# A change to a kernel

A Trainium2 kernel in raw Bass for eight cores. Each change is traced through the code before it is run; then its result is given, and at the end why.

## The inputs

The reference program's inputs, by name, type and shape, before any split over the cores:

~~~text
dense_ctx: float32 [1024, 16]
ids: int32 [1024, 39]
tbl_0: float32 [1000, 32]
tbl_1: float32 [1250, 32]
tbl_2: float32 [1000, 32]
tbl_3: float32 [1250, 32]
tbl_4: float32 [1000, 32]
tbl_5: float32 [1250, 32]
tbl_6: float32 [12500, 32]
tbl_7: float32 [1000, 32]
tbl_8: float32 [12500, 32]
tbl_9: float32 [12500, 32]
tbl_10: float32 [12500, 32]
tbl_11: float32 [125000, 32]
tbl_12: float32 [1250, 32]
tbl_13: float32 [1000, 32]
tbl_14: float32 [12500, 32]
tbl_15: float32 [125000, 32]
tbl_16: float32 [1250, 32]
tbl_17: float32 [1250, 32]
tbl_18: float32 [125000, 32]
tbl_19: float32 [12500, 32]
tbl_20: float32 [125000, 32]
tbl_21: float32 [125000, 32]
tbl_22: float32 [12500, 32]
tbl_23: float32 [12500, 32]
tbl_24: float32 [1250, 32]
tbl_25: float32 [1000, 32]
tbl_26: float32 [125000, 32]
tbl_27: float32 [12500, 32]
tbl_28: float32 [12500, 32]
tbl_29: float32 [12500, 32]
tbl_30: float32 [1000, 32]
tbl_31: float32 [1250, 32]
tbl_32: float32 [1000, 32]
tbl_33: float32 [1000, 32]
tbl_34: float32 [12500, 32]
tbl_35: float32 [1250, 32]
tbl_36: float32 [12500, 32]
tbl_37: float32 [1250, 32]
tbl_38: float32 [12500, 32]
W_top1: float32 [208, 512]
b_top1: float32 [512]
W_top2: float32 [512, 256]
b_top2: float32 [256]
W_top3: float32 [256, 1]
L0_rec_W1: float32 [1521, 128]
L0_rec_W2: float32 [2496, 128]
~~~

## The kernel

This version passes the check below.

~~~python
from contextlib import ExitStack
import numpy as np
import concourse.bass as bass
from concourse import mybir
from concourse.alu_op_type import AluOpType as ALU
F32 = mybir.dt.float32
BF16 = mybir.dt.bfloat16
U16 = mybir.dt.uint16
ACT = mybir.ActivationFunctionType
CORES = 8
B_ALL, F, D = 1024, 39, 32
B = B_ALL // CORES
K1, K2 = 128, 128
H = K1 // 2
DENSE = 16
TOP1, TOP2 = 512, 256
P = 128
Q = P // D
R = 4
BLOCK = Q * R
NBLK = B // BLOCK
NB = R * P
A = P // BLOCK
GATHERS = -(-F // A)
FPAD = GATHERS * A
PARTS = 3
PF = PARTS * FPAD
GROUPS = 3
GF = GROUPS * F
SHIFTS = [4, 3]
RIGHTS = len(SHIFTS)
LEFTS = max(SHIFTS)
CHUNKS = sum(SHIFTS)
PLANES = LEFTS + RIGHTS + 2
HALF = NB // 2
QF = Q * F
GRAM = H + F
DIAGS = 3
RUNS = 2
RRUN = R // RUNS
I2 = -(-F // 2)
KEPT_STEPS = I2
SIDE = RRUN * Q
M1, M2 = TOP1 // P, TOP2 // P
ONE = 0x3F80
ZERO_STEPS = KEPT_STEPS // GATHERS
AHEAD = 1
PIECES = [(0, GATHERS - 1), (GATHERS - 1, GATHERS)]
LAST = NBLK - 1
SPARE = FPAD - 1
MOVED = F - (GATHERS - 1) * A
assert MOVED == NBLK - 1 and SPARE == F
def partners(s):
    return sum(s < n for n in SHIFTS)
def chunk(s, p):
    return (2 * p + s) if s < 2 else (5, 6)[p] if s == 2 else 4
STEPS = [((0, 1), 0), ((0, 1), 1), ((3, 2), 0), ((2,), 1)]
LEFT_BANK = {0: 2, 1: 3, 3: 0, 2: 1}
def pair_fields(p, s):
    g, i = np.divmod(np.arange(GF), F)
    return (i + s) % F, (i + CHUNKS * g + sum(SHIFTS[:p + 1]) - 1) % F
def kept_places():
    return [(H * (i % 2), i // 2, i) for i in range(F)]
def one_hot():
    out = np.zeros((P, PLANES, P), np.uint16)
    arrays = [(np.arange(P) + s) % F for s in range(LEFTS)] + [pair_fields(p, 0)[1] for p in range(RIGHTS)]
    for n, field in enumerate(arrays):
        for part in range(PARTS):
            out[part * FPAD + field, n, np.arange(len(field))] = ONE
    out[np.arange(P), LEFTS + RIGHTS, np.arange(P)] = ONE
    out[np.arange(P), LEFTS + RIGHTS + 1, 2 * (np.arange(P) // D) + 1] = ONE
    return out
def dlrm_tower(nc, ids, table, one_hot_bits, identity, w1_pairs, w1_mirrored, w1_kept, w1_kept_mirrored,
               w2, w_top1, b_top1, w_top2, b_top2, w_top3, dense_t, out):
    with ExitStack() as ctx:
        def sb(name, shape, dt=F32):
            return ctx.enter_context(nc.sbuf_tensor(name, shape, dt))
        def pb(name, shape):
            return ctx.enter_context(nc.psum_tensor(name, shape, F32))
        def sem(name):
            return ctx.enter_context(nc.semaphore(name))
        ids_raw = sb("ids_raw", [P, NBLK + 1, GATHERS], mybir.dt.int32)
        idx = sb("idx", [P, NBLK, GATHERS], mybir.dt.int32)
        rows = sb("rows", [P, NBLK, GATHERS, D])
        xh = sb("xh", [P, NBLK, R, H + PF])
        xt = sb("xt", [PF, 2, NB], BF16)
        right = sb("right", [P, RIGHTS, NB])
        prod = sb("prod", [GF, 2, CHUNKS, NB])
        h1t = sb("h1t", [P, 2, HALF])
        xdiag = sb("xdiag", [P, DIAGS, R, Q, F])
        gh = sb("gh", [P, I2, NBLK, RUNS, SIDE])
        gx = sb("gx", [P, KEPT_STEPS, NBLK, RUNS, SIDE])
        bits = sb("bits", [P, PLANES, P], U16)
        ident = sb("ident", [P, P])
        w1s = sb("w1s", [GF, CHUNKS, H])
        w2s = sb("w2s", [P, I2, K2])
        w1k = sb("w1k", [P, KEPT_STEPS, K1 - H])
        w1k_a = sb("w1k_a", [P, KEPT_STEPS, K1 - H])
        w1k_b = sb("w1k_b", [P, KEPT_STEPS, K1 - H])
        wt1a = sb("wt1a", [K2, TOP1])
        wt1b = sb("wt1b", [H + DENSE, TOP1])
        wt2 = sb("wt2", [P, M1, TOP2])
        wt3 = sb("wt3", [P, M2])
        bt1 = sb("bt1", [P, M1])
        bt2 = sb("bt2", [P, M2])
        z2 = sb("z2", [K2, B])
        z1 = sb("z1", [H + DENSE, B])
        t1 = sb("t1", [P, M1, B])
        t2 = sb("t2", [P, M2, B])
        y = sb("y", [1, B])
        w1a = sb("w1a", [GF, CHUNKS, H])
        w1b = sb("w1b", [GF, CHUNKS, H])
        ps_pairs = pb("ps_pairs", [P, LEFTS, NB])
        ps_turn = pb("ps_turn", [P, NB])
        ps_tail = pb("ps_tail", [P, 1 + RUNS, NB])
        ps_xt = ps_turn[:].bitcast(BF16)[0:PF, 0:NB]
        high = xh[:].bitcast(BF16)[:, :, :, 2 * H + 1::2]
        picks = bits[:].bitcast(BF16)
        ident_b = picks[:, LEFTS + RIGHTS, :]
        own = bits[:, LEFTS + RIGHTS + 1, 0:2 * Q].bitcast(F32)
        NBANKS = LEFTS
        def main_of(n):
            return ps_tail[:, RUNS * (n % 2)]
        def gram_of(n):
            return ps_tail[:, n % 2:n % 2 + RUNS, 0:RRUN * QF].rearrange("j b (e i) -> j i b e", e=SIDE)
        ids_in = sem("ids_in")
        bits_in = sem("bits_in")
        w1_in = sem("w1_in")
        ident_in = sem("ident_in")
        weights_in = sem("weights_in")
        idx_ready = sem("idx_ready")
        idx_moved = sem("idx_moved")
        spare_zeroed = sem("spare_zeroed")
        gathered = [[sem(f"gathered{n}_{piece}") for piece in range(len(PIECES))] for n in range(NBLK)]
        out_done = sem("out_done")
        w1_added = sem("w1_added")
        w1_ready = sem("w1_ready")
        gx_zeroed = sem("gx_zeroed")
        w1k_ready = sem("w1k_ready")
        x_turned = sem("x_turned")
        rest_ready = sem("rest_ready")
        parts_ready = sem("parts_ready")
        xt_in_psum = sem("xt_in_psum")
        xt_ready = sem("xt_ready")
        diag_ready = sem("diag_ready")
        right_in_psum = sem("right_in_psum")
        right_ready = sem("right_ready")
        left_in_psum = sem("left_in_psum")
        prod_ready = sem("prod_ready")
        prod_used = sem("prod_used")
        h1t_ready = sem("h1t_ready")
        h1_turned = sem("h1_turned")
        h1_ready = sem("h1_ready")
        gram_full = sem("gram_full")
        gh_ready = sem("gh_ready")
        gx_ready = sem("gx_ready")
        bank_full = sem("bank_full")
        bank_read = sem("bank_read")
        block = ctx.enter_context(nc.Block())
        order = ([("sum2",), ("kept",)] + [("top1", m) for m in range(M1)] + [("top2", m) for m in range(M2)]
                 + [("top3", 0)])
        use = {what: n for n, what in enumerate(order)}
        bank = {what: ps_pairs[:, n % NBANKS] for what, n in use.items()}
        bank["kept",] = main_of(NBLK)
        fifth = [slice(n * I2 // 5, (n + 1) * I2 // 5) for n in range(5)]
        weights = ([(w1k_a[:, 0:10], w1_kept[:, 0:10]), (w1k_b[:, 0:10], w1_kept_mirrored[:, 0:10]),
                    (w1k_a[:, 10:], w1_kept[:, 10:]), (w1k_b[:, 10:], w1_kept_mirrored[:, 10:])]
                   + [(w2s[:, at], w2[:, at]) for at in fifth]
                   + [(wt1b[0:H], w_top1[0:H]), (wt1b[H:], w_top1[H + K2:]), (z1[H:], dense_t), (bt1[:], b_top1),
                      (bt2[:], b_top2), (wt3[:], w_top3), (wt1a[:], w_top1[H:H + K2]), (wt2[:, 0:2], w_top2[:, 0:2]),
                      (wt2[:, 2:], w_top2[:, 2:])])
        W_ALL = 16 * len(weights)
        FIRST, PER_BLOCK = 3, 2
        @block.sync
        def _(sp):
            sp.dma_start(ids_raw[:], ids).then_inc(ids_in, 16)
            sp.dma_start(bits[:], one_hot_bits).then_inc(bits_in, 16)
            sp.wait_ge(idx_ready, 1)
            for k in range(MOVED):
                sp.dma_start(idx[A - 1::A, k, GATHERS - 1:], idx[k::A, LAST, GATHERS - 1:]).then_inc(idx_moved, 16)
            sp.dma_start(w1a[:], w1_pairs).then_inc(w1_in, 16)
            sp.dma_start(w1b[:], w1_mirrored).then_inc(w1_in, 16)
            sp.dma_start(ident[:], identity).then_inc(ident_in, 16)
            sp.wait_ge(x_turned, len(PIECES))
            for dst, src in weights[:FIRST]:
                sp.dma_start(dst, src).then_inc(weights_in, 16)
            for n in range(NBLK):
                sp.wait_ge(right_ready, RIGHTS * n + 1)
                for dst, src in weights[FIRST + PER_BLOCK * n:FIRST + PER_BLOCK * (n + 1)]:
                    sp.dma_start(dst, src).then_inc(weights_in, 16)
        @block.gpsimd
        def _(pool):
            def gather(n, g):
                piece = next(k for k, (first, end) in enumerate(PIECES) if first <= g < end)
                nc.gpsimd.indirect_dma_start(
                    rows[:, n, g, :], None, table,
                    bass.IndirectOffsetOnAxis(ap=idx[:, n, g:g + 1], axis=0)).then_inc(gathered[n][piece], 16)
            def make_diag(n, q):
                if q == 0:
                    if n == 0:
                        pool.wait_ge(bits_in, 16)
                    if n >= DIAGS:
                        pool.wait_ge(gram_full, n - DIAGS + 1)
                    pool.wait_ge(x_turned, len(PIECES) * (n + 1))
                nc.gpsimd.tensor_scalar(xdiag[:, n % DIAGS, :, q, :], xh[:, n, :, H:GRAM], own[:, q:q + 1], None,
                                        op0=ALU.mult).then_inc(diag_ready, 1)
            def zero_gx(k):
                nc.gpsimd.memset(gx[:, k * ZERO_STEPS:(k + 1) * ZERO_STEPS], 0.0).then_inc(gx_zeroed, 1)
            pool.wait_ge(idx_ready, 1)
            for n in range(NBLK):
                for g in range(GATHERS - 1 if n == LAST else GATHERS):
                    if n == 1:
                        zero_gx(g)
                    if n == 0 and g == GATHERS - 1:
                        nc.gpsimd.memset(xh[:, LAST, :, H + SPARE:H + FPAD], 0.0).then_inc(spare_zeroed, 1)
                        pool.wait_ge(idx_moved, 16 * MOVED)
                    gather(n, g)
                if n >= AHEAD:
                    for q in range(Q):
                        make_diag(n - AHEAD, q)
            for n in range(NBLK - AHEAD, NBLK):
                for q in range(Q):
                    make_diag(n, q)
        @block.vector
        def _(dve):
            dve.wait_ge(ids_in, 16)
            nc.vector.tensor_tensor(idx[:], ids_raw[:, 0:NBLK], ids_raw[:, NBLK:].broadcast_to([P, NBLK, GATHERS]),
                                    ALU.add).then_inc(idx_ready, 1)
            dve.wait_ge(w1_in, 32)
            nc.vector.tensor_tensor(w1s[:], w1a[:], w1b[:], ALU.add).then_inc(w1_added, 1)
            dve.wait_ge(w1_added, 1)
            same = chunk(SHIFTS[0] - 1, 0)
            nc.vector.tensor_copy(w1s[0:F, same, :], w1a[0:F, same, :]).then_inc(w1_ready, 1)
            def x_part(n, part, piece):
                first, end = PIECES[piece]
                return slice(H + part * FPAD + first * A, H + part * FPAD + end * A)
            def high_half(n, part, piece):
                at = x_part(n, part, piece)
                return high[:, n, :, at.start - H:at.stop - H]
            def turn(n, piece):
                first, end = PIECES[piece]
                dve.wait_ge(gathered[n][piece], 16 * (end - first))
                nc.vector.transpose(xh[:, n, :, x_part(n, 0, piece)].rearrange("p r (g a) -> p g r a", a=A),
                                    rows[:, n, first:end].rearrange("p g (r a) -> p g r a", a=A)).then_inc(x_turned, 1)
            def split_once(n, piece, turned):
                dve.wait_ge(x_turned, turned)
                nc.vector.tensor_tensor(xh[:, n, :, x_part(n, 1, piece)], xh[:, n, :, x_part(n, 0, piece)],
                                        high_half(n, 0, piece), ALU.subtract).then_inc(rest_ready, 1)
            def split_twice(n, piece, turned):
                dve.wait_ge(rest_ready, turned)
                nc.vector.tensor_tensor(xh[:, n, :, x_part(n, 2, piece)], xh[:, n, :, x_part(n, 1, piece)],
                                        high_half(n, 1, piece), ALU.subtract).then_inc(parts_ready, 1)
            def bring(n):
                if n < LAST:
                    for piece in range(len(PIECES)):
                        turn(n, piece)
                        split_once(n, piece, len(PIECES) * n + piece + 1)
                        split_twice(n, piece, len(PIECES) * n + piece + 1)
                else:
                    turn(n, 0)
                    split_once(n, 0, len(PIECES) * (n + 1))
                    split_twice(n, 0, len(PIECES) * (n + 1))
            def bring_moved():
                dve.wait_ge(spare_zeroed, 1)
                dve.wait_ge(x_turned, len(PIECES) * LAST)
                nc.vector.tensor_copy(xh[:, LAST, :, H + F - MOVED:H + F],
                                      xh[:, 0:MOVED, :, H + SPARE].rearrange("p n r -> p r n")).then_inc(x_turned, 1)
                split_once(LAST, 1, len(PIECES) * LAST + 1)
                split_twice(LAST, 1, len(PIECES) * LAST + 1)
            def products(n, step):
                lefts, p = STEPS[step]
                if step < 2:
                    dve.wait_ge(right_ready, RIGHTS * n + step + 1)
                if step % 2 == 0:
                    dve.wait_ge(left_in_psum, LEFTS * n + 2 * (step // 2 + 1))
                if n >= 2:
                    dve.wait_ge(prod_used, len(STEPS) * (n - 2) + step + 1)
                first, count = chunk(lefts[0], p), len(lefts)
                bank0 = LEFT_BANK[lefts[0]]
                nc.vector.tensor_tensor(prod[:, n % 2, first:first + count, :], ps_pairs[0:GF, bank0:bank0 + count, :],
                                        right[0:GF, p].unsqueeze(1).broadcast_to([GF, count, NB]),
                                        ALU.mult).then_inc(prod_ready, 1)
            bring(0)
            for n in range(NBLK):
                for step in range(len(STEPS) - 1):
                    products(n, step)
                if n + 1 < NBLK:
                    bring(n + 1)
                products(n, len(STEPS) - 1)
                if n == LAST - 2:
                    bring_moved()
            dve.wait_ge(weights_in, W_ALL)
            nc.vector.tensor_tensor(w1k[:], w1k_a[:], w1k_b[:], ALU.add).then_inc(w1k_ready, 1)
            dve.wait_ge(gram_full, NBLK)
            dve.wait_ge(gh_ready, NBLK)
            for odd in range(2):
                steps = len(range(odd, F, 2))
                last = nc.vector.tensor_copy(gx[odd * H:odd * H + F, 0:steps, NBLK - 1],
                                             gram_of(NBLK - 1)[H:GRAM, odd::2])
            last.then_inc(gx_ready, 1)
        @block.scalar
        def _(act):
            def move_xt(n):
                act.wait_ge(xt_in_psum, n + 1)
                if n >= 2:
                    act.wait_ge(left_in_psum, LEFTS * (n - 1))
                nc.scalar.copy(xt[:, n % 2], ps_xt).then_inc(xt_ready, 1)
            def move_right(n, p):
                act.wait_ge(right_in_psum, RIGHTS * n + p + 1)
                nc.scalar.copy(right[0:GF, p], ps_pairs[0:GF, p]).then_inc(right_ready, 1)
            def move_h1t(n):
                act.wait_ge(prod_used, len(STEPS) * (n + 1))
                if n >= 2:
                    act.wait_ge(h1_turned, n - 1)
                nc.scalar.copy(h1t[:, n % 2, :], main_of(n)[:, 0:HALF]).then_inc(h1t_ready, 1)
            def move_h1(n):
                act.wait_ge(h1_turned, n + 1)
                dst = xh[:, n, :, 0:H].rearrange("p (b r) k -> p r b k", b=2)
                nc.scalar.copy(dst, main_of(n)[:, HALF:NB].rearrange("p (r b k) -> p r b k", r=R // 2, b=2))\
                  .then_inc(h1_ready, 1)
            def move_gh(n):
                act.wait_ge(gram_full, n + 1)
                for odd in range(2):
                    steps = len(range(odd, F, 2))
                    last = nc.scalar.copy(gh[odd * H:(odd + 1) * H, 0:steps, n], gram_of(n)[0:H, odd::2])
                last.then_inc(gh_ready, 1)
            def move_gx(n):
                if n == 0:
                    act.wait_ge(gx_zeroed, GATHERS)
                act.wait_ge(gram_full, n + 1)
                for odd in range(2):
                    steps = len(range(odd, F, 2))
                    last = nc.scalar.copy(gx[odd * H:odd * H + F, 0:steps, n], gram_of(n)[H:GRAM, odd::2])
                last.then_inc(gx_ready, 1)
            for n in range(NBLK + 1):
                if n < NBLK:
                    move_xt(n)
                if n >= 1:
                    move_h1t(n - 1)
                if n < NBLK:
                    move_right(n, 0)
                    move_right(n, 1)
                if n >= 1:
                    move_h1(n - 1)
                    move_gh(n - 1)
                if 1 <= n < NBLK:
                    move_gx(n - 1)
            def in_order(dst):
                return dst.rearrange("k (n q r) -> k n r q", q=Q, r=R)
            def as_summed(src):
                return src.rearrange("k (n r q) -> k n r q", q=Q, r=R)
            act.wait_ge(bank_full, use["sum2",] + 1)
            nc.scalar.copy(in_order(z2[:]), as_summed(bank["sum2",][:, 0:B])).then_inc(bank_read, 1)
            act.wait_ge(bank_full, use["kept",] + 1)
            for half in range(2):
                last = nc.scalar.copy(in_order(z1[0:K1 - H, half * B // 2:(half + 1) * B // 2]),
                                      as_summed(bank["kept",][half * H:(half + 1) * H, 0:B // 2]))
            last.then_inc(bank_read, 1)
            act.wait_ge(weights_in, W_ALL)
            for stage, count, dst, bias in (("top1", M1, t1, bt1), ("top2", M2, t2, bt2)):
                for m in range(count):
                    act.wait_ge(bank_full, use[stage, m] + 1)
                    nc.scalar.activation(dst[:, m, :], bank[stage, m][:, 0:B], ACT.Relu,
                                         bias=bias[:, m:m + 1]).then_inc(bank_read, 1)
            last = use["top3", 0]
            act.wait_ge(bank_full, last + 1)
            nc.scalar.copy(y[:], bank["top3", 0][0:1, 0:B]).then_inc(bank_read, 1)
            act.wait_ge(bank_read, last + 1)
            act.dma_start(out.rearrange("b o -> o b"), y[:]).then_inc(out_done, 16)
            act.wait_ge(out_done, 16)
        @block.tensor
        def _(pe):
            def turn_x(n):
                pe.wait_ge(parts_ready, len(PIECES) * (n + 1))
                if n >= 1:
                    pe.wait_ge(xt_ready, n)
                for r in range(R):
                    last = nc.tensor.transpose(ps_xt[:, r * P:(r + 1) * P], high[:, n, r], ident_b)
                last.then_inc(xt_in_psum, 1)
            def spread_right(n, p):
                if n >= 1:
                    pe.wait_ge(prod_ready, len(STEPS) * (n - 1) + 3 + p)
                nc.tensor.matmul(ps_pairs[:, p, :], picks[0:PF, LEFTS + p, :], xt[:, n % 2, :], start=True, stop=True)\
                  .then_inc(right_in_psum, 1)
            def spread_left(n, s):
                if s < 2:
                    if n >= 1:
                        pe.wait_ge(prod_ready, len(STEPS) * (n - 1) + 2)
                else:
                    pe.wait_ge(right_ready, RIGHTS * n + LEFT_BANK[s] + 1)
                nc.tensor.matmul(ps_pairs[:, LEFT_BANK[s], :], picks[0:PF, s, :], xt[:, n % 2, :], start=True, stop=True)\
                  .then_inc(left_in_psum, 1)
            def spread(n):
                pe.wait_ge(xt_ready, n + 1)
                spread_right(n, 0)
                spread_left(n, 0)
                spread_left(n, 1)
                spread_right(n, 1)
            def contract(n, s):
                if n == 0 and s == 0:
                    pe.wait_ge(w1_ready, 1)
                if n >= 2 and s == 0:
                    pe.wait_ge(gh_ready, n - 1)
                    pe.wait_ge(gx_ready, n - 1)
                pe.wait_ge(prod_ready, len(STEPS) * n + s + 1)
                for c in sorted(chunk(t, STEPS[s][1]) for t in STEPS[s][0]):
                    for half in range(2):
                        last = nc.tensor.matmul(main_of(n)[half * H:(half + 1) * H, 0:HALF], w1s[:, c, :],
                                                prod[:, n % 2, c, half * HALF:(half + 1) * HALF],
                                                start=(c == 0), stop=(c == CHUNKS - 1))
                last.then_inc(prod_used, 1)
            def turn_h1(n):
                if n == 0:
                    pe.wait_ge(ident_in, 16)
                pe.wait_ge(h1t_ready, n + 1)
                for r in range(R // 2):
                    at = slice(r * P, (r + 1) * P)
                    last = nc.tensor.transpose(main_of(n)[:, HALF:NB][:, at], h1t[:, n % 2, at], ident[:])
                last.then_inc(h1_turned, 1)
            def grams(n):
                pe.wait_ge(h1_ready, n + 1)
                pe.wait_ge(diag_ready, Q * (n + 1))
                if n >= 1:
                    pe.wait_ge(gh_ready, n)
                    pe.wait_ge(gx_ready, n)
                for k in range(RUNS):
                    for i in range(RRUN):
                        r = k * RRUN + i
                        last = nc.tensor.matmul(ps_tail[0:GRAM, n % 2 + k, i * QF:(i + 1) * QF], xh[:, n, r, 0:GRAM],
                                                xdiag[:, n % DIAGS, r].rearrange("p q i -> p (q i)"),
                                                start=True, stop=True)
                last.then_inc(gram_full, 1)
            def sum2():
                pe.wait_ge(weights_in, W_ALL)
                pe.wait_ge(gh_ready, NBLK)
                for n in range(I2):
                    of = slice(0, P if 2 * n + 1 < F else H)
                    last = nc.tensor.matmul(bank["sum2",][:, 0:B], w2s[of, n, :],
                                            gh[of, n].rearrange("k j b e -> k (j b e)"),
                                            start=(n == 0), stop=(n == I2 - 1))
                last.then_inc(bank_full, 1)
            def kept():
                pe.wait_ge(w1k_ready, 1)
                pe.wait_ge(gx_ready, NBLK)
                for n in range(KEPT_STEPS):
                    of = slice(0, F if n == KEPT_STEPS - 1 else H + F)
                    for half in range(2):
                        last = nc.tensor.matmul(bank["kept",][half * H:(half + 1) * H, 0:B // 2], w1k[of, n, :],
                                                gx[of, n, half * NBLK // 2:(half + 1) * NBLK // 2]
                                                .rearrange("k j b e -> k (j b e)"),
                                                start=(n == 0), stop=(n == KEPT_STEPS - 1))
                last.then_inc(bank_full, 1)
            def top(stage, outputs, operands):
                for k, (x, weight, made_by) in enumerate(operands):
                    pe.wait_ge(bank_read, use[made_by] + 1)
                    for m in outputs:
                        c = use[stage, m]
                        if k == 0 and c - NBANKS >= 0:
                            pe.wait_ge(bank_read, c - NBANKS + 1)
                        w = weight(m)
                        last = nc.tensor.matmul(bank[stage, m][0:w.shape[-1], 0:B], w, x[:],
                                                start=(k == 0), stop=(k == len(operands) - 1))
                        if k == len(operands) - 1:
                            last.then_inc(bank_full, 1)
            pe.wait_ge(bits_in, 16)
            for n in range(NBLK + 1):
                if n < NBLK:
                    turn_x(n)
                if n >= 1:
                    contract(n - 1, len(STEPS) - 1)
                if n < NBLK:
                    spread(n)
                if n >= 1:
                    turn_h1(n - 1)
                if n < NBLK:
                    spread_left(n, 3)
                    spread_left(n, 2)
                if n >= 1:
                    grams(n - 1)
                if n < NBLK:
                    for step in range(len(STEPS) - 1):
                        contract(n, step)
            sum2()
            kept()
            top("top1", range(M1), [(z2, lambda m: wt1a[:, m * P:(m + 1) * P], ("sum2",)),
                                    (z1, lambda m: wt1b[:, m * P:(m + 1) * P], ("kept",))])
            top("top2", range(M2), [(t1[:, k], lambda m, k=k: wt2[:, k, m * P:(m + 1) * P], ("top1", k))
                                    for k in range(M1)])
            top("top3", range(1), [(t2[:, k], lambda m, k=k: wt3[:, k:k + 1], ("top2", k)) for k in range(M2)])
def kernel(**inputs):
    from concourse import bacc
    from concourse.bass_utils import run_bass_kernel_spmd
    nc = bacc.Bacc("TRN2", target_bir_lowering=False, num_devices=1)
    per_core = [{} for _ in range(CORES)]
    def give(name, a, split=False):
        whole = None if split else np.ascontiguousarray(a)
        for core, arrays in enumerate(per_core):
            arrays[name] = np.ascontiguousarray(a[core]) if split else whole
        a = per_core[0][name]
        return nc.dram_tensor(name, a.shape, mybir.dt.from_np(a.dtype), kind="ExternalInput").ap()
    tables = [np.asarray(inputs[f"tbl_{f}"]) for f in range(F)]
    fields = np.minimum(np.arange(FPAD), F - 1)
    ids = np.asarray(inputs["ids"])[:, fields].reshape(CORES, NBLK, Q, R, GATHERS, A)
    ids = ids.transpose(0, 2, 3, 5, 1, 4).reshape(CORES, P, NBLK, GATHERS)
    start = np.concatenate([[0], np.cumsum([len(t) for t in tables])]).astype(np.int32)[fields]
    start = np.tile(start.reshape(GATHERS, A).T, (BLOCK, 1))
    ids = np.concatenate([ids, np.broadcast_to(start[None, :, None], (CORES, P, 1, GATHERS))], axis=2)
    w1 = np.asarray(inputs["L0_rec_W1"]).reshape(F, F, K1)
    forward = np.zeros((GF, CHUNKS, H), w1.dtype)
    mirrored = np.zeros((GF, CHUNKS, H), w1.dtype)
    for p in range(RIGHTS):
        for s in range(SHIFTS[p]):
            i, j = pair_fields(p, s)
            forward[:, chunk(s, p)], mirrored[:, chunk(s, p)] = w1[i, j, 0:H], w1[j, i, 0:H]
    forward[(GROUPS - 1) * F:, chunk(0, RIGHTS - 1)] = 0
    mirrored[(GROUPS - 1) * F:, chunk(0, RIGHTS - 1)] = 0
    w2 = np.asarray(inputs["L0_rec_W2"]).reshape(F, H, K2)
    w2_rows = np.zeros((P, I2, K2), w2.dtype)
    for odd in range(2):
        steps = len(range(odd, F, 2))
        w2_rows[odd * H:(odd + 1) * H, :steps] = w2[odd::2].transpose(1, 0, 2)
    kept = np.zeros((2, P, KEPT_STEPS, K1 - H), w1.dtype)
    for at, n, i in kept_places():
        kept[0, at:at + i + 1, n] = w1[i, :i + 1, H:]
        kept[1, at:at + i, n] = w1[:i, i, H:]
    out = nc.dram_tensor("out", (B, 1), F32, kind="ExternalOutput").ap()
    dlrm_tower(
        nc, give("ids", ids, split=True), give("table", np.concatenate(tables)),
        give("one_hot", one_hot()), give("identity", np.eye(P, dtype=np.float32)),
        give("w1_pairs", forward), give("w1_mirrored", mirrored),
        give("w1_kept", kept[0]), give("w1_kept_mirrored", kept[1]), give("w2", w2_rows),
        give("w_top1", np.asarray(inputs["W_top1"])),
        give("b_top1", np.asarray(inputs["b_top1"]).reshape(M1, P).T),
        give("w_top2", np.asarray(inputs["W_top2"]).reshape(M1, P, TOP2).transpose(1, 0, 2)),
        give("b_top2", np.asarray(inputs["b_top2"]).reshape(M2, P).T),
        give("w_top3", np.asarray(inputs["W_top3"]).reshape(M2, P).T),
        give("dense_t", np.asarray(inputs["dense_ctx"]).reshape(CORES, B, DENSE).transpose(0, 2, 1), split=True), out)
    results = run_bass_kernel_spmd(nc, per_core, core_ids=list(range(CORES))).results
    return np.concatenate([results[core]["out"] for core in range(CORES)], axis=0)
~~~

## The check

Each version is built for the chip and then run in the instruction-level simulator with its race detector on. The run must end, and the outputs must be finite and agree with the reference within bounds. A version can fail by a data race, a semaphore race, a deadlock, NaN or inf, wrong values, a read of memory that it has not written, or a refusal by the build. The simulator fills memory that was never written with NaN and refuses most reads of bytes that still belong to an earlier tile.

## Change 1, to the kernel above

~~~diff
--- before.py
+++ after.py
@@ -47,6 +47,7 @@
 AHEAD = 1
 PIECES = [(0, GATHERS - 1), (GATHERS - 1, GATHERS)]
 LAST = NBLK - 1
+WEIGHTS_ADDED = 3
 SPARE = FPAD - 1
 MOVED = F - (GATHERS - 1) * A
 assert MOVED == NBLK - 1 and SPARE == F
@@ -136,7 +137,12 @@
         w1_added = sem("w1_added")
         w1_ready = sem("w1_ready")
         gx_zeroed = sem("gx_zeroed")
+        w1k_in = sem("w1k_in")
         w1k_ready = sem("w1k_ready")
+        late_h1t_ready = sem("late_h1t_ready")
+        late_h1_ready = sem("late_h1_ready")
+        late_gh_ready = sem("late_gh_ready")
+        late_gx_ready = sem("late_gx_ready")
         x_turned = sem("x_turned")
         rest_ready = sem("rest_ready")
         parts_ready = sem("parts_ready")
@@ -169,8 +175,9 @@
                    + [(wt1b[0:H], w_top1[0:H]), (wt1b[H:], w_top1[H + K2:]), (z1[H:], dense_t), (bt1[:], b_top1),
                       (bt2[:], b_top2), (wt3[:], w_top3), (wt1a[:], w_top1[H:H + K2]), (wt2[:, 0:2], w_top2[:, 0:2]),
                       (wt2[:, 2:], w_top2[:, 2:])])
-        W_ALL = 16 * len(weights)
-        FIRST, PER_BLOCK = 3, 2
+        KEPT_LOADS = 4
+        W_ALL = 16 * (len(weights) - KEPT_LOADS)
+        FIRST, PER_BLOCK = 4, 2
         @block.sync
         def _(sp):
             sp.dma_start(ids_raw[:], ids).then_inc(ids_in, 16)
@@ -182,8 +189,8 @@
             sp.dma_start(w1b[:], w1_mirrored).then_inc(w1_in, 16)
             sp.dma_start(ident[:], identity).then_inc(ident_in, 16)
             sp.wait_ge(x_turned, len(PIECES))
-            for dst, src in weights[:FIRST]:
-                sp.dma_start(dst, src).then_inc(weights_in, 16)
+            for dst, src in weights[:KEPT_LOADS]:
+                sp.dma_start(dst, src).then_inc(w1k_in, 16)
             for n in range(NBLK):
                 sp.wait_ge(right_ready, RIGHTS * n + 1)
                 for dst, src in weights[FIRST + PER_BLOCK * n:FIRST + PER_BLOCK * (n + 1)]:
@@ -289,15 +296,19 @@
                 products(n, len(STEPS) - 1)
                 if n == LAST - 2:
                     bring_moved()
-            dve.wait_ge(weights_in, W_ALL)
-            nc.vector.tensor_tensor(w1k[:], w1k_a[:], w1k_b[:], ALU.add).then_inc(w1k_ready, 1)
+                if n == WEIGHTS_ADDED:
+                    dve.wait_ge(w1k_in, 16 * KEPT_LOADS)
+                    nc.vector.tensor_tensor(w1k[:], w1k_a[:], w1k_b[:], ALU.add).then_inc(w1k_ready, 1)
+            dve.wait_ge(prod_used, len(STEPS) * NBLK)
+            nc.vector.tensor_copy(h1t[:, LAST % 2, P:], main_of(LAST)[:, P:2 * P]).then_inc(late_h1t_ready, 1)
+            dve.wait_ge(h1_turned, LAST + 2)
+            nc.vector.tensor_copy(xh[:, LAST, 1::2, 0:H],
+                                  main_of(LAST)[:, HALF + P:NB].rearrange("p (b k) -> p b k", b=2))\
+              .then_inc(late_h1_ready, 1)
             dve.wait_ge(gram_full, NBLK)
-            dve.wait_ge(gh_ready, NBLK)
-            for odd in range(2):
-                steps = len(range(odd, F, 2))
-                last = nc.vector.tensor_copy(gx[odd * H:odd * H + F, 0:steps, NBLK - 1],
-                                             gram_of(NBLK - 1)[H:GRAM, odd::2])
-            last.then_inc(gx_ready, 1)
+            odd_steps = len(range(1, F, 2))
+            nc.vector.tensor_copy(gh[H:2 * H, 0:odd_steps, LAST], gram_of(LAST)[0:H, 1::2]).then_inc(late_gh_ready, 1)
+            nc.vector.tensor_copy(gx[H:H + F, 0:odd_steps, LAST], gram_of(LAST)[H:GRAM, 1::2]).then_inc(late_gx_ready, 1)
         @block.scalar
         def _(act):
             def move_xt(n):
@@ -312,15 +323,20 @@
                 act.wait_ge(prod_used, len(STEPS) * (n + 1))
                 if n >= 2:
                     act.wait_ge(h1_turned, n - 1)
-                nc.scalar.copy(h1t[:, n % 2, :], main_of(n)[:, 0:HALF]).then_inc(h1t_ready, 1)
+                own_part = HALF if n < LAST else P
+                nc.scalar.copy(h1t[:, n % 2, 0:own_part], main_of(n)[:, 0:own_part]).then_inc(h1t_ready, 1)
             def move_h1(n):
                 act.wait_ge(h1_turned, n + 1)
-                dst = xh[:, n, :, 0:H].rearrange("p (b r) k -> p r b k", b=2)
-                nc.scalar.copy(dst, main_of(n)[:, HALF:NB].rearrange("p (r b k) -> p r b k", r=R // 2, b=2))\
-                  .then_inc(h1_ready, 1)
+                if n < LAST:
+                    dst = xh[:, n, :, 0:H].rearrange("p (b r) k -> p r b k", b=2)
+                    nc.scalar.copy(dst, main_of(n)[:, HALF:NB].rearrange("p (r b k) -> p r b k", r=R // 2, b=2))\
+                      .then_inc(h1_ready, 1)
+                else:
+                    nc.scalar.copy(xh[:, n, 0::2, 0:H], main_of(n)[:, HALF:HALF + P].rearrange("p (b k) -> p b k", b=2))\
+                      .then_inc(h1_ready, 1)
             def move_gh(n):
                 act.wait_ge(gram_full, n + 1)
-                for odd in range(2):
+                for odd in range(2 if n < LAST else 1):
                     steps = len(range(odd, F, 2))
                     last = nc.scalar.copy(gh[odd * H:(odd + 1) * H, 0:steps, n], gram_of(n)[0:H, odd::2])
                 last.then_inc(gh_ready, 1)
@@ -328,7 +344,7 @@
                 if n == 0:
                     act.wait_ge(gx_zeroed, GATHERS)
                 act.wait_ge(gram_full, n + 1)
-                for odd in range(2):
+                for odd in range(2 if n < LAST else 1):
                     steps = len(range(odd, F, 2))
                     last = nc.scalar.copy(gx[odd * H:odd * H + F, 0:steps, n], gram_of(n)[H:GRAM, odd::2])
                 last.then_inc(gx_ready, 1)
@@ -343,7 +359,7 @@
                 if n >= 1:
                     move_h1(n - 1)
                     move_gh(n - 1)
-                if 1 <= n < NBLK:
+                if n >= 1:
                     move_gx(n - 1)
             def in_order(dst):
                 return dst.rearrange("k (n q r) -> k n r q", q=Q, r=R)
@@ -415,10 +431,15 @@
                 pe.wait_ge(h1t_ready, n + 1)
                 for r in range(R // 2):
                     at = slice(r * P, (r + 1) * P)
+                    if n == LAST and r == 1:
+                        last.then_inc(h1_turned, 1)
+                        pe.wait_ge(late_h1t_ready, 1)
                     last = nc.tensor.transpose(main_of(n)[:, HALF:NB][:, at], h1t[:, n % 2, at], ident[:])
                 last.then_inc(h1_turned, 1)
             def grams(n):
                 pe.wait_ge(h1_ready, n + 1)
+                if n == LAST:
+                    pe.wait_ge(late_h1_ready, 1)
                 pe.wait_ge(diag_ready, Q * (n + 1))
                 if n >= 1:
                     pe.wait_ge(gh_ready, n)
@@ -433,6 +454,7 @@
             def sum2():
                 pe.wait_ge(weights_in, W_ALL)
                 pe.wait_ge(gh_ready, NBLK)
+                pe.wait_ge(late_gh_ready, 1)
                 for n in range(I2):
                     of = slice(0, P if 2 * n + 1 < F else H)
                     last = nc.tensor.matmul(bank["sum2",][:, 0:B], w2s[of, n, :],
@@ -442,6 +464,7 @@
             def kept():
                 pe.wait_ge(w1k_ready, 1)
                 pe.wait_ge(gx_ready, NBLK)
+                pe.wait_ge(late_gx_ready, 1)
                 for n in range(KEPT_STEPS):
                     of = slice(0, F if n == KEPT_STEPS - 1 else H + F)
                     for half in range(2):
~~~

### Trace

1. The hunks in order.
- `WEIGHTS_ADDED = 3` is new.
- Five semaphores are new: `w1k_in`, `late_h1t_ready`, `late_h1_ready`, `late_gh_ready`, `late_gx_ready`.
- `W_ALL` loses the four kept loads, and `FIRST` goes from 3 to 4.
- SP sends the first four loads to `w1k_in`.
- The Vector engine forms `w1k` inside the loop. After the loop it takes half of `h1t`, half of `xh`'s h1 columns, and the odd halves of `gh` and `gx` for block 7.
- The Scalar copies for block 7 shrink to the other halves, and `move_gx(7)` now runs there.
- PE increments `h1_turned` twice in block 7, and waits on the late semaphores in `turn_h1`, `grams`, `sum2` and `kept`.

2. Weight loads. The list has 4 + 5 + 9 = 18 entries. SP issues entries 0..3 on `w1k_in` (64 in all). Blocks 0..7 then issue `weights[4+2n:6+2n]`: 4,5 at n=0, 10,11 at n=3, 16,17 at n=6, and nothing at n=7. That is 14 loads, so `weights_in` ends at 224 = `W_ALL`. None is dropped or doubled.

3. The `w1k` add. At n=3 the wait is `dve.wait_ge(w1k_in, 16 * KEPT_LOADS)`, the full count of all four DMAs, so partial completions cannot satisfy it. SP issues these loads after `x_turned` >= 2, which `bring(0)` supplies, so no cycle forms. PE reads `w1k` only after `w1k_ready`. The removed Vector wait on `weights_in` guarded only this add. PE and Scalar keep their own waits for the other weights.

4. `h1_turned` values. Blocks 0..6 give 7. In block 7 the r=0 transpose gives 8 and the r=1 transpose gives 9. Scalar `move_h1(7)` waits for 8 and the Vector engine waits for `LAST + 2` = 9. All increments come from PE, whose matmuls complete in program order, so each value has one meaning.

5. Is there a deadlock at the tail? `contract(7,3)` brings `prod_used` to 32. Scalar then gives `h1t_ready` 8 and Vector gives `late_h1t_ready`. PE transposes r=0, then r=1. Scalar gives `h1_ready` 8, Vector gives `late_h1_ready`, and `grams(7)` runs. It needs `gh_ready` and `gx_ready` >= 7, which Scalar gave in iteration 7 (n=6: `gx_ready` 7 arrives with `move_gx(6)`). Then `gram_full` is 8, and `gh_ready`, `gx_ready` and both late semaphores follow. The chain has no loop.

6. Shapes and mapping. The old destination `(b r)` with b=2 sends r'=0 to tiles 0,2 and r'=1 to tiles 1,3. The new `0::2` from columns 256:384 and `1::2` from 384:512 match, each [128, 2, 64]. For `gh` and `gx`, `1::2` of 39 gives 19 steps, and both sides are [64 or 39, 19, 2, 8]. Scalar covers the 20 even steps. Together every old byte is written.

7. Could the Vector write `h1t[:, 1, P:]` overtake PE's read of it in `turn_h1(5)`? The wait is for `prod_used` 32, set by `contract(7,3)`, issued two iterations after `turn_h1(5)`. PE matmuls complete in order, so that read is finished. The write of `gx[..., 7]` against the Pool's zeroing is ordered through `gram_full` 8, PE's wait on `gx_ready` 7, and Scalar's wait on `gx_zeroed`.

8. PSUM at the h1t copies. `main_of(7)` is `ps_tail[:, 2]`, one 2 KiB bank. Scalar waits for `prod_used` 32 and reads columns 0:128 on all partitions. Vector waits for the same 32 and reads columns 128:256 of the same bank. Does anything order the two? Scalar signals `h1t_ready`, which Vector never waits for, and `late_h1t_ready` is awaited only by PE. The Trainium skill's PSUM page says two engines on one bank and quadrant collide even when both read and even at disjoint columns. No line separates these two.

9. PE in the same bank. The r=0 transpose waits only for `h1t_ready` 8 and writes columns 256:384 of bank 2. `late_h1t_ready` is awaited only before r=1, so Vector may still be reading columns 128:256. Next, the r=1 transpose writes 384:512 after `late_h1t_ready`, while Scalar's `move_h1(7)`, released at `h1_turned` 8, reads 256:384. `h1_ready` is awaited only in `grams`. These are PE writes against reads in one bank and the same quadrants, unordered in both directions. Bytes do not overlap, so values would be right if only bytes counted.

10. Gram copies. `gram_of(7)` covers banks 1 and 2. Scalar reads even steps after `gram_full` 8. Vector reads odd steps after the same count, and `dve.wait_ge(gh_ready, NBLK)`, which kept Vector off until Scalar's gh copies were complete, is gone. The gh reads share partitions 0:64 and both banks; the gx reads share 64:103. This is another unordered pair. In the old code the last `gx` copy was on Vector, and Scalar had nothing in these banks after `gh_ready` 8, so the pair was separate.

11. Other banks. `sum2` uses `ps_pairs` bank 0, whose last reader is Vector's step 2 in block 7, ordered before. `kept` writes `ps_tail[:, 0]`, apart from banks 1 and 2. In the loop, `grams(n)` still waits for the earlier `gh` and `gx`.

12. Legality of the new operands. The Vector copies take one PSUM input and write fp32 to SBUF, with start partitions 0 or 64. SBUF does not grow beyond before. Nothing is refused here.

13. Weighing. Arithmetic, counts, coverage and byte-level ordering all close. What stays open is bank 2 of `ps_tail` in block 7: first Scalar against Vector behind the same `prod_used` value, then the r=0 transpose against Vector's read, then r=1 against Scalar's read, then the gram reads. The first pair starts from one semaphore value, so overlap is nearly certain. The forecast is a PSUM bank conflict reported as a race. The doubt is that the ranges are disjoint in bytes, and a detector that looks at bytes only would let the version through.

Verdict before the run: it fails with a data race (chance of passing: 37 in 100).

### Result

The version failed with a data race.

~~~text
PsumBankConflict: PSUM bank conflict (core 0): Activation READ(ps_tail) and the earlier DVE READ(ps_tail) both use PSUM bank 7, partitions 0-31, and nothing orders them: the earlier instruction is DVE instruction #85 and engine Activation is only synchronized with DVE instructions through #84.
Prior Instruction I-461 : DVE TensorCopy wait:S[prod_used]>=32 out=[dt.float32@h1t_set+384:[[512, 128], [1, 128]]] in=[dt.float32@ps_tail_set+1152:[[1536, 128], [1, 128]]]  update:S[late_h1t_ready]++1
Current Instruction I-601 : ACT TensorCopy wait:S[h1_turned]>=6 out=[dt.float32@h1t_set+256:[[512, 128], [1, 128]]] in=[dt.float32@ps_tail_set+1024:[[1536, 128], [1, 128]]]  update:S[h1t_ready]++1
~~~

## Trying a fix

Step 8 found it: DVE I-461 reads columns 128:256 and Activation I-601 columns 0:128 of `ps_tail` bank 2, the message's bank 7, unordered behind `prod_used` 32. Steps 9 and 10 hold too. Splitting by partitions, 0:64 against 64:128, separates the readers; PE must await both.

~~~diff
--- before.py
+++ after.py
@@ -142,6 +142,4 @@
         late_h1t_ready = sem("late_h1t_ready")
         late_h1_ready = sem("late_h1_ready")
-        late_gh_ready = sem("late_gh_ready")
-        late_gx_ready = sem("late_gx_ready")
         x_turned = sem("x_turned")
         rest_ready = sem("rest_ready")
@@ -301,13 +299,14 @@
                     nc.vector.tensor_tensor(w1k[:], w1k_a[:], w1k_b[:], ALU.add).then_inc(w1k_ready, 1)
             dve.wait_ge(prod_used, len(STEPS) * NBLK)
-            nc.vector.tensor_copy(h1t[:, LAST % 2, P:], main_of(LAST)[:, P:2 * P]).then_inc(late_h1t_ready, 1)
-            dve.wait_ge(h1_turned, LAST + 2)
-            nc.vector.tensor_copy(xh[:, LAST, 1::2, 0:H],
-                                  main_of(LAST)[:, HALF + P:NB].rearrange("p (b k) -> p b k", b=2))\
+            nc.vector.tensor_copy(h1t[H:P, LAST % 2, :], main_of(LAST)[H:P, 0:HALF]).then_inc(late_h1t_ready, 1)
+            dve.wait_ge(h1_turned, LAST + 1)
+            nc.vector.tensor_copy(xh[H:P, LAST, :, 0:H].rearrange("p (b r) k -> p r b k", b=2),
+                                  main_of(LAST)[H:P, HALF:NB].rearrange("p (r b k) -> p r b k", r=R // 2, b=2))\
               .then_inc(late_h1_ready, 1)
             dve.wait_ge(gram_full, NBLK)
-            odd_steps = len(range(1, F, 2))
-            nc.vector.tensor_copy(gh[H:2 * H, 0:odd_steps, LAST], gram_of(LAST)[0:H, 1::2]).then_inc(late_gh_ready, 1)
-            nc.vector.tensor_copy(gx[H:H + F, 0:odd_steps, LAST], gram_of(LAST)[H:GRAM, 1::2]).then_inc(late_gx_ready, 1)
+            for odd in range(2):
+                steps = len(range(odd, F, 2))
+                last = nc.vector.tensor_copy(gx[odd * H:odd * H + F, 0:steps, LAST], gram_of(LAST)[H:GRAM, odd::2])
+            last.then_inc(gx_ready, 1)
         @block.scalar
         def _(act):
@@ -324,18 +323,15 @@
                 if n >= 2:
                     act.wait_ge(h1_turned, n - 1)
-                own_part = HALF if n < LAST else P
-                nc.scalar.copy(h1t[:, n % 2, 0:own_part], main_of(n)[:, 0:own_part]).then_inc(h1t_ready, 1)
+                own_part = P if n < LAST else H
+                nc.scalar.copy(h1t[0:own_part, n % 2, :], main_of(n)[0:own_part, 0:HALF]).then_inc(h1t_ready, 1)
             def move_h1(n):
                 act.wait_ge(h1_turned, n + 1)
-                if n < LAST:
-                    dst = xh[:, n, :, 0:H].rearrange("p (b r) k -> p r b k", b=2)
-                    nc.scalar.copy(dst, main_of(n)[:, HALF:NB].rearrange("p (r b k) -> p r b k", r=R // 2, b=2))\
-                      .then_inc(h1_ready, 1)
-                else:
-                    nc.scalar.copy(xh[:, n, 0::2, 0:H], main_of(n)[:, HALF:HALF + P].rearrange("p (b k) -> p b k", b=2))\
-                      .then_inc(h1_ready, 1)
+                own_part = P if n < LAST else H
+                dst = xh[0:own_part, n, :, 0:H].rearrange("p (b r) k -> p r b k", b=2)
+                nc.scalar.copy(dst, main_of(n)[0:own_part, HALF:NB].rearrange("p (r b k) -> p r b k", r=R // 2, b=2))\
+                  .then_inc(h1_ready, 1)
             def move_gh(n):
                 act.wait_ge(gram_full, n + 1)
-                for odd in range(2 if n < LAST else 1):
+                for odd in range(2):
                     steps = len(range(odd, F, 2))
                     last = nc.scalar.copy(gh[odd * H:(odd + 1) * H, 0:steps, n], gram_of(n)[0:H, odd::2])
@@ -345,5 +341,5 @@
                     act.wait_ge(gx_zeroed, GATHERS)
                 act.wait_ge(gram_full, n + 1)
-                for odd in range(2 if n < LAST else 1):
+                for odd in range(2):
                     steps = len(range(odd, F, 2))
                     last = nc.scalar.copy(gx[odd * H:odd * H + F, 0:steps, n], gram_of(n)[H:GRAM, odd::2])
@@ -360,5 +356,5 @@
                     move_h1(n - 1)
                     move_gh(n - 1)
-                if n >= 1:
+                if 1 <= n < NBLK:
                     move_gx(n - 1)
             def in_order(dst):
@@ -430,9 +426,8 @@
                     pe.wait_ge(ident_in, 16)
                 pe.wait_ge(h1t_ready, n + 1)
+                if n == LAST:
+                    pe.wait_ge(late_h1t_ready, 1)
                 for r in range(R // 2):
                     at = slice(r * P, (r + 1) * P)
-                    if n == LAST and r == 1:
-                        last.then_inc(h1_turned, 1)
-                        pe.wait_ge(late_h1t_ready, 1)
                     last = nc.tensor.transpose(main_of(n)[:, HALF:NB][:, at], h1t[:, n % 2, at], ident[:])
                 last.then_inc(h1_turned, 1)
@@ -455,5 +450,4 @@
                 pe.wait_ge(weights_in, W_ALL)
                 pe.wait_ge(gh_ready, NBLK)
-                pe.wait_ge(late_gh_ready, 1)
                 for n in range(I2):
                     of = slice(0, P if 2 * n + 1 < F else H)
@@ -465,5 +459,4 @@
                 pe.wait_ge(w1k_ready, 1)
                 pe.wait_ge(gx_ready, NBLK)
-                pe.wait_ge(late_gx_ready, 1)
                 for n in range(KEPT_STEPS):
                     of = slice(0, F if n == KEPT_STEPS - 1 else H + F)
~~~

Scalar now reads partitions 0:64 and Vector 64:128 or 64:103, so no quadrant is shared. PE transposes after both `h1t` copies and runs `grams` after both `xh` copies. `h1_turned`, `gh_ready` and `gx_ready` each end at 8; `gram_full` 8 orders Vector's last `gx_ready` increment behind Scalar's seventh. The remaining risks are a detector coarser than quadrants, which the message's partitions 0-31 argue against, and the missing direct `gh_ready` wait. Chance of passing: 90 in 100.

The patched version passed the check.

The run confirms the patched version under the check; it was not run on a chip. The patch cures the fault: Scalar and Vector now read different quadrants, and PE awaits both. It gives up the overlap of the r=0 transpose with Vector's `h1t` copy and of the r=1 transpose with Scalar's h1 copy, and the Vector engine's share of the last `gh` copy and Scalar's share of the last `gx` copy. What remains is the split of h1t and h1, the early `w1k` add, and a last `gx` copy on Vector that no longer waits for Scalar's `gh` copy. No run tested a hunk alone.

## Why change 1 failed

The rule that decides the case is on the Trainium skill's PSUM page: two engines must not access one bank and quadrant at once, while different quadrants of one bank may be accessed together. In the passing kernel Scalar alone made the h1t and h1 copies, PE was ordered around them, and `dve.wait_ge(gh_ready, NBLK)` kept Vector's last Gram read behind Scalar's. If the accesses overlap on a chip, that page gives `PSUM_COLLISION` and mostly wrong data for the readers, so a chip is at risk; that was not run.

The trace in hindsight. Step 8 decided it. The result settles the doubt in step 13: the detector objects to disjoint bytes of one bank, even for two reads. The list of open conflicts in step 13 is incomplete: Scalar's h1 copy, released at `h1_turned` 8, is unordered against both Vector's h1t copy and Vector's h1 copy in the same bank and quadrants. The further conflicts, these and those of steps 9 and 10, are not named by the message and so are not confirmed by a run of their own. The patched version has none of them: PE transposes only after both h1t copies, both h1 copies wait for both transposes and use different partitions, 0:64 for Scalar and 64:128 for Vector, and the Gram readers use different partitions, 0:64 for Scalar and 64:103 for Vector.

To carry over. When a PSUM evacuation is split between Scalar and Vector, check that the two parts lie in different banks or quadrants, or that a wait orders them; disjoint columns of one bank are not enough, even for reads. Check PE writes to that bank in the same way.
